# A change to a kernel

A Trainium2 kernel in Tile for eight cores. Each change is traced through the code before it is run; then its result is given, and at the end why.

## The inputs

From the reference program:

~~~python
kernel_name = 'mk_seq_postln_d1_jaxref_r8_38d937'
~~~

The reference program's inputs, by name, type and shape, before any split over the cores:

~~~text
L0_attn_u: bfloat16 [4, 1024, 128]
L0_attn_W_in: bfloat16 [256, 128]
L0_attn_log_lambda: bfloat16 [256]
L0_attn_W_out: bfloat16 [128, 256]
L0_attn_D: bfloat16 [128]
L0_ffn_ln1_w: bfloat16 [128]
L0_ffn_ln2_w: bfloat16 [128]
L0_ffn_Wq: bfloat16 [128, 128]
L0_ffn_bq: bfloat16 [128]
L0_ffn_Wk: bfloat16 [128, 32]
L0_ffn_bk: bfloat16 [32]
L0_ffn_Wv: bfloat16 [128, 32]
L0_ffn_bv: bfloat16 [32]
L0_ffn_qn_w: bfloat16 [8]
L0_ffn_kn_w: bfloat16 [8]
L0_ffn_Wg: bfloat16 [8, 8]
L0_ffn_bg: bfloat16 [8]
L0_ffn_Wo: bfloat16 [128, 128]
L0_ffn_bo: bfloat16 [128]
L0_ffn_Wr: bfloat16 [128, 8]
L0_ffn_br: bfloat16 [8]
L0_ffn_W1: bfloat16 [8, 128, 512]
L0_ffn_b1: bfloat16 [8, 512]
L0_ffn_W2: bfloat16 [8, 256, 128]
L0_ffn_b2: bfloat16 [8, 128]
~~~

## The kernel

This version passes the check below.

~~~python
import numpy as np
import ml_dtypes
import concourse.bass as bass
from concourse import mybir
BF = mybir.dt.bfloat16
F32 = mybir.dt.float32
I32 = mybir.dt.int32
ACTF = mybir.ActivationFunctionType
ALU = mybir.AluOpType
P = 128
NEG = -1.0e30
FILL = 368
LIM = 60.0
LIM_BITS = int(np.float32((LIM / 8.0 ** 0.5) ** 0.5).view(np.int32))
def input_shard_spec():
    return {"L0_attn_u": (("core_a", "core_b"), None, None)}
def _tables():
    inv_freq = 1.0 / 10000.0 ** (np.arange(0, 8, 2, dtype=np.float64) / 8.0)
    rope = np.zeros((2, P, 4, 2, 3, 8), np.float32)
    p = np.arange(P)
    for par in range(2):
        for c in range(4):
            toks = [128 * (2 * c + p // 64) + 64 * par + p % 64]
            for b in range(2):
                half = np.where(p < 64, par, 1 - par)
                toks.append(128 * (2 * c + b) + 64 * half + p % 64)
            for h in range(3):
                f = toks[h][:, None] * inv_freq[None, :]
                rope[par, :, c, 0, h, :] = np.concatenate([np.cos(f), np.cos(f)], 1)
                rope[par, :, c, 1, h, :] = np.concatenate([-np.sin(f), np.sin(f)], 1)
    kmask = np.zeros((2, P, 1), np.float32)
    kmask[0, 64:] = 1.0
    bdmask = (p[:, None] // 8 == p[None, :] // 8).astype(np.float32)
    rep = (np.arange(8)[:, None] == p[None, :] % 8).astype(np.float32)
    return rope, kmask, bdmask, rep
def kernel(tc, ins, outs):
    nc = tc.nc
    bf = ml_dtypes.bfloat16
    rope_np, kmask_np, bd_np, rep_np = _tables()
    rk_np = np.concatenate([rope_np.reshape(2, P, 192), kmask_np], 2)
    rope_d = nc.inline_tensor(rk_np.astype(bf), "rope_c")
    bd_d = nc.inline_tensor(bd_np.astype(bf), "bd_c")
    rep_d = nc.inline_tensor(rep_np.astype(bf), "rep_c")
    u, W_in, ll, W_out, D = (ins["L0_attn_" + n] for n in ("u", "W_in", "log_lambda", "W_out", "D"))
    (ln1_w, ln2_w, Wq, bq, Wk, bk, Wv, bv, qn_w, kn_w, Wg, bg, Wo, bo, Wr, br, W1, b1, W2, b2) = (
        ins["L0_ffn_" + n]
        for n in "ln1_w ln2_w Wq bq Wk bk Wv bv qn_w kn_w Wg bg Wo bo Wr br W1 b1 W2 b2".split()
    )
    out = outs[0]
    E_ = mybir.EngineType
    V, S, G, T = nc.vector, nc.scalar, nc.gpsimd, nc.tensor
    def col(ap):
        return ap[:].unsqueeze(1)
    def row(ap, n=P):
        return ap[:].partition_broadcast(n)
    with (
        tc.sbuf_pool(name="const", bufs=1) as cp,
        tc.sbuf_pool(name="work", bufs=2) as wp,
        tc.sbuf_pool(name="pt", bufs=4) as pp,
        tc.psum_pool(name="ps_s", bufs=2) as ps_s,
        tc.psum_pool(name="ps_a", bufs=1) as ps_a,
        tc.psum_pool(name="ps_m", bufs=3) as ps_m,
    ):
        def mm(o, l, r, start=True, stop=True, **k):
            return T.matmul(o, l, r, start=start, stop=stop, skip_group_check=True, **k)
        def psm(shape, dt=F32):
            return ps_m.tile(shape, dt, name="psm", tag="psm")
        def ct(shape, dt, name):
            return cp.tile(shape, dt, name=name)
        u_nat = ct([P, 8, P], BF, "u_nat")
        uv = u[0].rearrange("(b p) d -> p b d", p=P)
        win_nat = ct([P, 2, P], BF, "win_nat")
        wout_nat = ct([P, P, 2], BF, "wout_nat")
        llt = ct([P, 2], BF, "llt")
        Dt = ct([P, 1], BF, "Dt")
        l1 = ct([P, 2], BF, "l1")
        wqkv_n = ct([P, 192], BF, "wqkv_n")
        bqkv = ct([P, 192], BF, "bqkv")
        wqk = ct([P, 2, 8], BF, "wqk")
        rk = ct([P, 193], BF, "rk")
        sm8 = ct([8, 12], BF, "sm8")
        eyeb = ct([P, P], BF, "eyeb")
        eye = ct([P, P], F32, "eye")
        onec = ct([P, 1], BF, "onec")
        epsc = ct([P, 3], F32, "epsc")
        qpd = ct([P, 4, 4, 128], BF, "qpd")
        kpd = ct([P, 8, 128], BF, "kpd")
        vaug = ct([P, 8, 4, 9], BF, "vaug")
        lam = ct([P, 2], F32, "lam")
        oml = ct([P, 2], F32, "oml")
        el = ct([P, 2], F32, "el")
        winT = ct([P, 256], BF, "winT")
        uT = ct([P, 4, 2, 2, 64], BF, "uT")
        xs = [ct([P, 4, 2, 2, 64], BF, f"xs{h}") for h in range(2)]
        KT = ct([P, 8, 4, P], BF, "KT")
        Q4 = ct([P, 4, 4, P], BF, "Q4")
        x1b = ct([P, 4, P], F32, "x1b")
        x1s = ct([P, 4, P], F32, "x1s")
        rope = ct([P, 4, 2, 24, 8], BF, "rope")
        w8 = ct([P, 8], F32, "w8")
        woc = ct([P, 2, P], BF, "woc")
        wot = ct([P, 2, P], F32, "wot")
        wom = ct([P, 2], F32, "wom")
        Df = ct([P, 2], F32, "Df")
        dc = ct([P, P], BF, "dc")
        l1f = ct([P, 2], F32, "l1f")
        wqkv = ct([P, 192], BF, "wqkv")
        rep = ct([8, P], BF, "rep")
        bdm = ct([P, P], BF, "bdm")
        bo_b = ct([P, P], BF, "bo_b")
        wo_n = ct([P, P], BF, "wo_n")
        wr_n = ct([P, 8], BF, "wr_n")
        br_b = ct([P, 8], BF, "br_b")
        w1 = ct([P, 8, 512], BF, "w1")
        w2 = ct([P, 8, 2, P], BF, "w2")
        b1p = ct([16, 512], BF, "b1p")
        b2p = ct([16, P], BF, "b2p")
        one1 = ct([P, 1], F32, "one1")
        wmax = ct([1, 1], F32, "wmax")
        tri = ct([P, 2, P], F32, "tri")
        smax = ct([P, 4, 16], F32, "smax")
        wz = ct([P, 512], BF, "wz")
        wgr = ct([8, 16, 8], BF, "wgr")
        wgbd = ct([P, P], BF, "wgbd")
        bgn = ct([P, 1], F32, "bgn")
        wrf = ct([P, 8], F32, "wrf")
        gather = [ct([P, 8, P], BF, f"gather{c}") for c in range(4)]
        mine = [ct([P, P], BF, f"mine{c}") for c in range(4)]
        rkv = rk[:, 0:192].rearrange("p (c t h d) -> p c t h d", c=4, t=2, h=3)
        kpv = kpd[:].rearrange("p b (g r) -> p b g r", g=4)
        qpv = qpd[:].rearrange("p c j (g r) -> p c (j g) r", g=4)
        spar = nc.gpsimd.partition_id() % 2
        tpar = nc.tensor.partition_id() % 2
        tpar = nc.tensor.snap(tpar)
        toth = nc.tensor.snap(1 - tpar)
        def half(t, c, sel):
            return t[:, c, :, bass.ds(sel, 1), :]
        def loads():
            D_ = nc.sync.dma_start
            D_(out=u_nat[:, 0:2, :], in_=uv[:, 0:2, :])
            nc.scalar.dma_start(out=wqk[:, 1, :], in_=row(kn_w))
            D_(out=wqk[:, 0, :], in_=row(qn_w))
            nc.scalar.dma_start(out=llt[:], in_=ll[:].rearrange("(p h) -> p h", h=2))
            D_(out=win_nat[:], in_=W_in[:, :].rearrange("(p h) d -> p h d", h=2))
            S.preload_act_table_set("natural_log_exp_and_others")
            D_(out=wout_nat[:], in_=W_out[:, :].rearrange("d (p h) -> d p h", h=2))
            nc.gpsimd.dma_start(
                out=rk[:], in_=rope_d[bass.ds(spar, 1), :, :].rearrange("o p a -> (o p) a"),
            )
            G.memset(qpd[:, 2:4], 0.0)
            D_(out=Dt[:], in_=col(D))
            D_(out=u_nat[:, 2:4, :], in_=uv[:, 2:4, :])
            D_(out=wqkv_n[:, 0:128], in_=Wq[:, :])
            D_(out=wqkv_n[:, 128:160], in_=Wk[:, :])
            D_(out=wqkv_n[:, 160:192], in_=Wv[:, :])
            D_(out=l1[:, 0:1], in_=col(ln1_w))
            D_(out=u_nat[:, 4:6, :], in_=uv[:, 4:6, :])
            D_(out=bqkv[:, 0:128], in_=row(bq))
            D_(out=bqkv[:, 128:160], in_=row(bk))
            D_(out=bqkv[:, 160:192], in_=row(bv))
            D_(out=u_nat[:, 6:8, :], in_=uv[:, 6:8, :])
            D_(out=sm8[:, 2:3], in_=col(bg))
            D_(out=sm8[:, 3:11], in_=Wg[:, :])
            D_(out=rep[:], in_=rep_d[:, :])
            D_(out=bdm[:], in_=bd_d[:, :])
            D_(out=l1[:, 1:2], in_=col(ln2_w))
            D_(out=bo_b[:], in_=row(bo))
            D_(out=wo_n[:], in_=Wo[:, :])
            D_(out=wr_n[:], in_=Wr[:, :])
            D_(out=br_b[:], in_=row(br))
            D_(out=w1[:], in_=W1[:, :, :].rearrange("e d f -> d e f"))
            D_(out=w2[:], in_=W2[:, :, :].rearrange("e (h f) d -> f e h d", h=2))
            D_(out=b1p[0:8, :], in_=b1[:, :])
            D_(out=b2p[8:16, :], in_=b2[:, :])
        def expand_rope(c):
            for t in range(2):
                wr_ = wp.tile([P, 1, 8], F32, name="wr_")
                G.tensor_tensor(wr_[:, 0, :], rkv[:, c, t, 0, :], w8[:], ALU.mult)
                G.tensor_copy(rope[:, c, t, 0:16, :], wr_[:].to_broadcast([P, 16, 8]))
            for t in range(2):
                G.tensor_copy(
                    rope[:, c, t, 16:24, :].rearrange("p (b g) d -> p b g d", b=2),
                    rkv[:, c, t, 1:3, :].unsqueeze(2).to_broadcast([P, 2, 4, 8]),
                )
        heads = {}
        def head_in(c):
            pt = psm([P, 1024], BF)
            for b in range(2):
                T.transpose(pt[:, 128 * b : 128 * b + 128], u_nat[:, 2 * c + b, :], eyeb[:])
            S.activation(uT[:, c].rearrange("p a b c -> p (a b c)"), pt[:, 0:256], ACTF.Copy)
        def head_proj(c):
            heads[c] = up = ps_s.tile([P, 2, 256], F32, name="hd", tag="sps")
            for h in range(2):
                mm(up[:, h, :], winT[:, 128 * h : 128 * h + 128], uT[:, c].rearrange("p a b c -> p (a b c)"))
        def head_out(c):
            up = cp.tile([P, 2, 256], F32, name=f"up{c}")
            S.activation(up[:], heads[c][:], ACTF.Copy)
            heads[c] = up
        def scan(c, h):
            up = heads[c]
            init = 0.0 if c == 0 else xs[h][:, c - 1, 1, 1, 63:64]
            V.tensor_tensor_scan(
                xs[h][:, c].rearrange("p a b c -> p (a b c)"),
                lam[:, h : h + 1].to_broadcast([P, 256]),
                up[:, h, :], init, ALU.mult, ALU.add,
            )
        def prep(c, lite=False):
            yield 1
            zc = psm([P, 512])
            zcv = zc[:, 0:256].rearrange("p (b s i) -> p b s i", b=2, s=2)
            sels = ((0, tpar), (1, toth))
            for s_, sel in sels:
                mm(zcv[:, :, s_, :], dc[:], half(uT, c, sel), start=(s_ == 0), stop=False)
                mm(zcv[:, :, s_, :], eyeb[:], half(uT, c, sel), start=False, stop=False)
            for h in range(2):
                for s_, sel in sels:
                    mm(zcv[:, :, s_, :], woc[:, h, :], half(xs[h], c, sel), start=False, stop=(h == 1))
            yield 1
            z32 = wp.tile([P, 2, 2, 64], F32, name="z32")
            zv = z32[:].rearrange("p a b c -> p (a b c)")
            if c < 2:
                S.activation(zv, zc[:, 0:256], ACTF.Copy)
            else:
                V.tensor_copy(zv, zc[:, 0:256])
            yield 0
            zof = wp.tile([P, 2, 64], F32, name="zof")
            zcb = wp.tile([P, 3, 2, 64], BF, name="zcb")
            zcv2 = zcb[:].rearrange("p k b i -> p k (b i)")
            zsq = wp.tile([P, 3, 2, 64], BF, name="zsq")
            zsv = zsq[:].rearrange("p k b i -> p k (b i)")
            V.tensor_copy(zcb[:, 0:2].rearrange("p k b i -> p (k b i)"), zv)
            if c < 2:
                S.activation(zsq[:, 0:2].rearrange("p k b i -> p (k b i)"), zv, ACTF.Square)
            else:
                V.tensor_tensor(zsq[:, 0:2].rearrange("p k b i -> p (k b i)"), zv, zv, ALU.mult)
            V.tensor_copy(zcb[:, 2], zcb[:, 0:2, 0, :])
            G.tensor_copy(zof[:], z32[:, :, 0, :])
            yield 1
            G.tensor_copy(zsq[:, 2], zsq[:, 0:2, 0, :])
            qk = zc
            st = zc[:, 256:259]
            zo = zc[:, 260:388]
            for b in range(2):
                mm(st[:, b : b + 1], zsv[:, b], onec[:])
            for b in range(2):
                o = qk[:, 128:256].rearrange("p (t b n) -> p b t n", t=2, b=2)[:, b]
                mm(o, zcv2[:, b], wqkv[:, 128:192].rearrange("p (t n) -> p t n", t=2))
            mm(qk[:, 0:128], zcv2[:, 2], wqkv[:, 0:128])
            mm(st[:, 2:3], zsv[:, 2], onec[:])
            yield 1
            vv = wp.tile([P, 4], F32, name="vv")
            S.activation(vv[:, 0:3], st, ACTF.Ln, scale=1.0 + 1e-6, bias=epsc[:, 0:1])
            av = wp.tile([P, 4], F32, name="av")
            S.activation(av[:, 0:3], vv[:, 0:3], ACTF.Exp, scale=-0.5)
            S.activation(vv[:, 3:4], st[:, 2:3], ACTF.Ln, bias=epsc[:, 1:2])
            S.activation(av[:, 3:4], vv[:, 3:4], ACTF.Exp, scale=-0.5)
            yield 0
            X = wp.tile([P, 192], BF, name="X")
            V.scalar_tensor_tensor(X[:, 0:128], qk[:, 0:128], av[:, 2:3], bqkv[:, 0:128], ALU.mult, ALU.add)
            for b in range(2):
                V.scalar_tensor_tensor(
                    X[:, 128 + 32 * b : 160 + 32 * b], qk[:, 128 + 32 * b : 160 + 32 * b], av[:, b : b + 1],
                    bqkv[:, 128:160], ALU.mult, ALU.add,
                )
            sq = wp.tile([P, 192], BF, name="sq")
            V.tensor_tensor(sq[:], X[:], X[:], ALU.mult)
            t1 = wp.tile([P, 192], BF, name="t1")
            V.tensor_tensor(t1[:], X[:], rope[:, c, 0].rearrange("p h d -> p (h d)"), ALU.mult)
            ss = wp.tile([P, 24], F32, name="ss")
            V.tensor_reduce(ss[:], sq[:].rearrange("p (h d) -> p h d", d=8), mybir.AxisListType.X, ALU.add)
            for b in range(2):
                V.scalar_tensor_tensor(
                    vaug[:, 2 * c + b, :, 0:8],
                    qk[:, 192 + 32 * b : 224 + 32 * b].rearrange("p (g d) -> p g d", d=8), av[:, b : b + 1],
                    bqkv[:, 160:192].rearrange("p (g d) -> p g d", d=8), ALU.mult, ALU.add,
                )
            yield 1
            if not lite:
                T.transpose(zo, zof[:].rearrange("p b i -> p (b i)"), eye[:])
            yield 1
            S.activation(ss[:], ss[:], ACTF.Ln, scale=1.0 / 8, bias=epsc[:, 2:3])
            rr = wp.tile([P, 24], F32, name="rr")
            S.activation(rr[:], ss[:], ACTF.Exp, scale=-0.5)
            t2 = wp.tile([P, 192], BF, name="t2")
            t2v = t2[:].rearrange("p (h a d) -> p h a d", a=2, d=4)
            Xv = X[:].rearrange("p (h a d) -> p h a d", a=2, d=4)
            rv = rope[:, c, 1].rearrange("p h (a d) -> p h a d", a=2)
            for a in range(2):
                V.tensor_tensor(t2v[:, :, a, :], Xv[:, :, 1 - a, :], rv[:, :, a, :], ALU.mult)
            V.tensor_tensor(t1[:], t1[:], t2[:], ALU.add)
            yield 0
            V.tensor_tensor(
                kpv[:, 2 * c : 2 * c + 2, :, 0:8],
                t1[:, 128:192].rearrange("p (b g d) -> p b g d", b=2, d=8),
                rr[:, 16:24].rearrange("p (b g) -> p b g", b=2).unsqueeze(3).to_broadcast([P, 2, 4, 8]),
                ALU.mult,
            )
            V.tensor_tensor(
                qpd[:, c].rearrange("p j (g r) -> p j g r", g=4)[:, :, :, 0:8],
                t1[:, 0:128].rearrange("p (g j d) -> p j g d", j=4, d=8),
                rr[:, 0:16].rearrange("p (g j) -> p j g", j=4).unsqueeze(3).to_broadcast([P, 4, 4, 8]),
                ALU.mult,
            )
            if c and not lite:
                V.tensor_scalar(x1s[:, c, :], zo, av[:, 3:4], None, ALU.mult)
            yield 1
            tk = psm([P, 1024], BF)
            tq = ps_s.tile([P, 2, 512], F32, name="tq", tag="sps")[:, 0, :].bitcast(BF) if c == 0 else tk[:, 256:768]
            for b in range(2):
                T.transpose(tk[:, 128 * b : 128 * b + 128], kpd[:, 2 * c + b, :], eyeb[:])
            for j in range(4):
                T.transpose(tq[:, 128 * j : 128 * j + 128], qpd[:, c, j, :], eyeb[:])
            yield 1
            for g in range(4):
                r = slice(32 * g, 32 * g + 32)
                V.tensor_copy(KT[r, 2 * c : 2 * c + 2, g, :], tk[r, 0:256].rearrange("p (b k) -> p b k", b=2))
            if c == 0:
                S.activation(Q4[:, c].rearrange("p j q -> p (j q)"), tq[:, 0:512], ACTF.Copy)
            else:
                V.tensor_copy(Q4[:, c].rearrange("p j q -> p (j q)"), tq[:, 0:512])
            if c == 0 and not lite:
                V.tensor_scalar(x1s[:, c, :], zo, av[:, 3:4], None, ALU.mult)
            yield 1
        units = [(c, kb, gp) for c in range(4) for kb in range(2 * c + 2) for gp in range(2)]
        accs, prs, Os, spss = {}, {}, {}, {}
        def score(i):
            c, kb, gp = units[i]
            q0 = 64 if kb == 2 * c + 1 else 0
            sps = spss[i] = ps_s.tile([P, 2, 4, P], F32, name="sps", tag="sps")
            for gi in range(2):
                mm(sps[:, gi, :, q0:128], KT[:, kb, 2 * gp + gi, :], Q4[:, c, :, q0:128])
        def score_bound():
            V.tensor_reduce(wmax[:], wqk[0:1].rearrange("p a b -> p (a b)"), mybir.AxisListType.X, ALU.max,
                            apply_absolute_value=True)
        def big_scores():
            v = nc.values_load(wmax[:].bitcast(I32), engines=[E_.PE, E_.Activation, E_.DVE, E_.Pool])
            return v > LIM_BITS
        def row_max(c):
            for j in range(4):
                for b in range(c + 1):
                    t = ps_s.tile([P, 2, 4, P], F32, name="smx", tag="sps")
                    for k in range(2):
                        mm(t[:, k], Q4[:, c, j, :], KT[:, 2 * b + k, :, :])
                    if b == c:
                        V.tensor_tensor(t[:], t[:], tri[:].unsqueeze(2).to_broadcast([P, 2, 4, P]), ALU.add)
                    V.tensor_reduce(
                        smax[:, b, 4 * j : 4 * j + 4], t[:].rearrange("p b g k -> p g b k"), mybir.AxisListType.XY, ALU.max,
                    )
            V.tensor_reduce(
                qpv[:, c, :, 8], smax[:, 0 : c + 1, :].rearrange("p b h -> p h b"), mybir.AxisListType.X, ALU.max, negate=True,
            )
        def expo(i):
            c, kb, gp = units[i]
            q0 = 64 if kb == 2 * c + 1 else 0
            sps = spss.pop(i)
            pr = prs[i] = pp.tile([P, 2, 4, P], BF, name="pr")
            S.activation(
                pr[:].rearrange("p a j q -> p (a j) q")[:, :, q0:128],
                sps[:].rearrange("p a j q -> p (a j) q")[:, :, q0:128],
                ACTF.Exp,
            )
            if kb >= 2 * c:
                dq = pr[0:64].rearrange("p a j q -> p (a j) q")[:, :, q0 : q0 + 64]
                G.affine_select(
                    dq, dq, pattern=[[0, 8], [1, 64]], compare_op=ALU.is_ge, fill=0.0, base=0,
                    channel_multiplier=-1,
                )
        def weigh(i):
            c, kb, gp = units[i]
            q0 = 64 if kb == 2 * c + 1 else 0
            pr = prs.pop(i)
            if c not in accs:
                accs[c] = ps_a.tile([P, 512], F32, name="acc", tag="acc")
            acc = accs[c][:, 0:144].rearrange("p (h d) -> p h d", d=9)
            last = kb == 2 * c + 1
            for gi in range(2):
                g = 2 * gp + gi
                for j in range(4):
                    mm(
                        acc[q0:128, 4 * g + j, :], pr[:, gi, j, q0:128], vaug[:, kb, g, :],
                        start=(kb == 0 and g == 0 and j == 0), stop=last,
                    )
            if FILL and not (last and gp == 1):
                mm(accs[c][:, 144 : 144 + FILL], eyeb[:], wz[:, 0:FILL], start=False, stop=False)
            if last and gp == 1:
                rden = wp.tile([P, 16], F32, name="rden")
                V.reciprocal(rden[:], acc[:, :, 8])
                O = Os[c] = wp.tile([P, 16, 8], BF, name="O")
                V.tensor_tensor(O[:], acc[:, :, 0:8], rden[:].unsqueeze(2).to_broadcast([P, 16, 8]), ALU.mult)
        def post(c):
            O = Os.pop(c)
            tail = c == 3
            pa = psm([P, 512])
            oT_ = pa[:, 0:64].bitcast(BF)
            T.transpose(oT_, O[:].rearrange("p h d -> p (h d)"), eyeb[:])
            G.tensor_tensor(x1b[:, c, :], x1s[:, c, :], bo_b[:], ALU.add)
            yield 1
            OT = wp.tile([P, P], BF, name="OT")
            V.tensor_copy(OT[:], oT_)
            yield 1
            gp_ = pa[:, 128:256]
            mm(gp_, wgbd[:], OT[:])
            xT = psm([P, 512])[:, 0:128] if tail else pa[:, 0:128]
            if tail:
                mm(xT, x1b[:, c, :], eye[:], start=True, stop=False)
            yield 1
            tg = wp.tile([P, P], F32, name="tg")
            S.activation(tg[:], gp_, ACTF.Exp, bias=bgn[:], scale=-1.0)
            S.activation(tg[:], tg[:], ACTF.Ln, bias=1.0)
            S.activation(tg[:], tg[:], ACTF.Exp, scale=-1.0)
            og = wp.tile([P, P], BF, name="og")
            V.tensor_tensor(og[:], tg[:], OT[:], ALU.mult)
            yield 1
            if not tail:
                mm(xT, x1b[:, c, :], eye[:], start=True, stop=False)
            mm(xT, wo_n[:], og[:], start=False, stop=True)
            ao = pa[:, 256:384]
            mm(ao, og[:], wo_n[:])
            yield 1
            xTf = wp.tile([P, P], F32, name="xTf")
            S.activation(xTf[:], xT, ACTF.Copy)
            x2 = wp.tile([P, P], F32, name="x2")
            V.tensor_tensor(x2[:], ao, x1b[:, c, :], ALU.add)
            junk = wp.tile([P, P], F32, name="junk")
            ms = wp.tile([P, 1], F32, name="ms")
            V.tensor_tensor_reduce(
                out=junk[:], in0=x2[:], in1=x2[:], op0=ALU.mult, op1=ALU.add, scale=1.0 / P, scalar=1e-6,
                accum_out=ms[:],
            )
            xTb = wp.tile([P, P], BF, name="xTb")
            V.tensor_scalar(xTb[:], xTf[:], l1f[:, 1:2], None, ALU.mult)
            yield 1
            lg = pa[:, 384:392]
            mm(lg, xTf[:], wrf[:])
            r2 = wp.tile([P, 1], F32, name="r2")
            lm = wp.tile([P, 1], F32, name="lm")
            s2 = wp.tile([P, 1], F32, name="s2")
            S.activation(lm[:], ms[:], ACTF.Ln)
            S.activation(r2[:], lm[:], ACTF.Exp, scale=-0.5)
            S.activation(s2[:], lm[:], ACTF.Exp, scale=0.5)
            x12 = wp.tile([P, P], F32, name="x12")
            G.tensor_tensor(x12[:], x1s[:, c, :], x2[:], ALU.add)
            yield 1
            lgs = wp.tile([P, 8], F32, name="lgs")
            V.scalar_tensor_tensor(lgs[:], lg, r2[:], br_b[:], ALU.mult, ALU.add)
            mx = wp.tile([P, 1], F32, name="mx")
            V.tensor_reduce(mx[:], lgs[:], mybir.AxisListType.X, ALU.max)
            eq = wp.tile([P, 8], F32, name="eq")
            V.tensor_scalar(eq[:], lgs[:], mx[:], None, ALU.is_ge)
            cnt = wp.tile([P, 8], F32, name="cnt")
            V.tensor_tensor_scan(cnt[:], one1[:].to_broadcast([P, 8]), eq[:], 0.0, ALU.mult, ALU.add)
            oh = wp.tile([P, 16], BF, name="oh")
            V.scalar_tensor_tensor(oh[:, 0:8], cnt[:], 1.0, eq[:], ALU.is_equal, ALU.mult)
            V.tensor_scalar(oh[:, 8:16], oh[:, 0:8], r2[:], None, ALU.mult)
            yield 1
            mk = wp.tile([P, 8, P], BF, name="mk")
            hm = wp.tile([P, 8, P], BF, name="hm")
            if tail:
                mbs = ps_s.tile([P, 2, 4, P], F32, name="mbs", tag="sps")
                mb = [mbs[:, 0], mbs[:, 1]]
            else:
                mb = [None, None]
            def mask(i):
                if not tail:
                    t = psm([P, 4, P])
                    mb[i] = t[:]
                for e in range(4):
                    k = 8 + 4 * i + e
                    mm(mb[i][:, e, :], oh[:, k : k + 1].to_broadcast([P, P]), eyeb[:])
            def mask_out(i):
                if i == 0:
                    S.activation(mk[:, 4 * i : 4 * i + 4, :], mb[i], ACTF.Copy)
                else:
                    V.tensor_copy(mk[:, 4 * i : 4 * i + 4, :], mb[i])
            def mask_in(i):
                V.tensor_tensor(
                    hm[:, 4 * i : 4 * i + 4, :], mk[:, 4 * i : 4 * i + 4, :],
                    xTb[:].unsqueeze(1).to_broadcast([P, 4, P]), ALU.mult,
                )
            oT = pa[:, 400:464].bitcast(BF)
            T.transpose(oT[0:16, :], oh[:], eyeb[:])
            mask(0)
            yield 1
            mask_out(0)
            ohT = wp.tile([16, P], BF, name="ohT")
            V.tensor_copy(ohT[:], oT[0:16, :])
            mask_in(0)
            yield 1
            mask(1)
            yield 1
            mask_out(1)
            mask_in(1)
            yield 1
            uu = psm([P, 4, P])
            def up_(e):
                for f in range(4):
                    mm(uu[:, f, :], w1[:, e, 128 * f : 128 * f + 128], hm[:, e, :],
                       start=(e == 0 and f == 0), stop=False)
            for e in range(8):
                up_(e)
                if e in (1, 3, 5):
                    yield 1
            for f in (2, 3, 0, 1):
                mm(uu[:, f, :], b1p[:, 128 * f : 128 * f + 128], ohT[:], start=False, stop=True)
            yy = pa[:, 0:128]
            mm(yy, ohT[:], b2p[:], start=True, stop=False)
            yield 1
            tt = wp.tile([P, 2, P], F32, name="tt")
            S.activation(tt[:], uu[:, 2:4, :], ACTF.Exp, scale=-1.0)
            S.activation(tt[:], tt[:], ACTF.Ln, bias=1.0)
            S.activation(tt[:], tt[:], ACTF.Exp, scale=-1.0)
            act = wp.tile([P, 2, P], BF, name="act")
            V.tensor_tensor(act[:], tt[:], uu[:, 0:2, :], ALU.mult)
            am = wp.tile([P, 2, 8, P], BF, name="am")
            for h in range(2):
                V.tensor_tensor(
                    am[:, h], mk[:], act[:, h, :].unsqueeze(1).to_broadcast([P, 8, P]), ALU.mult
                )
                yield 1
                for e in range(8):
                    mm(yy, am[:, h, e, :], w2[:, e, h, :], start=False, stop=(h == 1 and e == 7))
            yield 1
            z2 = wp.tile([P, P], F32, name="z2")
            V.scalar_tensor_tensor(z2[:], yy, s2[:], x12[:], ALU.mult, ALU.add)
            bs = wp.tile([P, 6], F32, name="bs")
            V.bn_stats(bs[:], z2[:])
            mv = wp.tile([P, 2], F32, name="mv")
            V.bn_aggr(mv[:], bs[:])
            yield 1
            rf = wp.tile([P, 1], F32, name="rf")
            S.activation(rf[:], mv[:, 1:2], ACTF.Ln, bias=epsc[:, 1:2])
            S.activation(rf[:], rf[:], ACTF.Exp, scale=-0.5)
            yield 1
            V.tensor_scalar(mine[c][:], z2[:], mv[:, 0:1], rf[:], ALU.subtract, ALU.mult)
            send(c)
        ov = out[:, :, :].rearrange("b (c h s i) d -> c h i b s d", c=4, h=2, s=2)
        def send(c):
            with tc.collective(replica_groups=[list(range(8))], shared_outs=[gather[c][:]], sems=1) as cc:
                (recv,) = cc.sems
                inc = cc.remote_dma_broadcast_einops(gather[c][:], mine[c][:], remote_sem=recv, repeat="R p f -> S p R f")
                cc.wait_inc(recv, inc, acquire=[gather[c][:]])
            for h in range(2):
                for s_ in range(2):
                    (nc.sync, nc.scalar if c == 3 else nc.sync)[s_].dma_start(
                        out=ov[c, h, :, :, s_, :],
                        in_=gather[c][64 * h : 64 * h + 64].rearrange("p (b s) d -> p b s d", s=2)[:, :, s_, :],
                    )
        def late_weights():
            pt = psm([P, 512])
            V.tensor_copy(wgr[:], sm8[:, 3:11].unsqueeze(1).to_broadcast([8, 16, 8]))
            mm(pt[:, 0:128], rep[:], wgr[:].rearrange("p a b -> p (a b)"))
            mm(pt[:, 128:129], rep[:], sm8[:, 2:3])
            V.tensor_tensor(wgbd[:], pt[:, 0:128], bdm[:], ALU.mult)
            V.tensor_scalar(bgn[:], pt[:, 128:129], -1.0, None, ALU.mult)
            V.tensor_copy(l1f[:, 1:2], l1[:, 1:2])
            V.tensor_scalar(wrf[:], wr_n[:], l1f[:, 1:2], None, ALU.mult)
        def warm(k):
            t = psm([P, 512])
            for _ in range(k):
                mm(t[:], eyeb[:], wz[:])
        def step(g, n=1):
            for _ in range(n):
                next(g, None)
        def advance(g):
            while next(g, 1) == 0:
                pass
        def first():
            pt = psm([P, 1024], BF)
            for h in range(2):
                T.transpose(pt[:, 128 * h : 128 * h + 128], win_nat[:, h, :], eyeb[:])
            V.tensor_copy(winT[:], pt[:, 0:256])
            S.activation(el[:], llt[:], ACTF.Exp, scale=-1.0)
            S.activation(
                KT[:, 0:4].rearrange("p b g k -> p b (g k)"), wz[:].unsqueeze(1).to_broadcast([P, 4, 512]), ACTF.Copy,
            )
            V.tensor_scalar_add(el[:], el[:], 1.0)
            V.reciprocal(lam[:], el[:])
            V.tensor_scalar(oml[:], lam[:], -1.0, 1.0, ALU.mult, ALU.add)
            head_proj(0)
            pt = psm([P, 1024], BF)
            for h in range(2):
                T.transpose(pt[:, 128 * h : 128 * h + 128], wout_nat[:, :, h], eyeb[:])
            for h in range(2):
                S.activation(wot[:, h, :], pt[:, 128 * h : 128 * h + 128], ACTF.Copy, scale=oml[:, h : h + 1],
                             accum_out=wom[:, h : h + 1])
            scan(0, 0)
            V.tensor_copy(Df[:, 0:1], Dt[:])
            V.tensor_scalar(Df[:, 1:2], Dt[:], 1.0 / P, 1.0 / P, ALU.mult, ALU.add)
            V.tensor_scalar(dc[:], eye[:], Df[:, 0:1], Df[:, 1:2], ALU.mult, ALU.subtract)
            scan(0, 1)
            V.tensor_scalar(wom[:], wom[:], 1.0 / P, None, ALU.mult)
            for h in range(2):
                V.tensor_scalar(woc[:, h, :], wot[:, h, :], wom[:, h : h + 1], None, ALU.subtract)
        def masks():
            for c in range(4):
                for h in range(2):
                    G.memset(qpv[64 * h : 64 * h + 64, c, :, 9 + 2 * c + h], NEG)
            G.memset(kpv[:, :, :, 8], 1.0)
            for b in range(8):
                G.tensor_copy(kpv[:, b, :, 9 + b], rk[:, 192:193].to_broadcast([P, 4]))
            G.memset(vaug[:, :, :, 8], 1.0)
        def w8_():
            G.tensor_tensor(w8[:], wqk[:, 0, :], wqk[:, 1, :], ALU.mult)
            G.tensor_scalar(w8[:], w8[:], 8.0 ** -0.5, None, ALU.mult)
        def wqkv_():
            V.tensor_copy(l1f[:, 0:1], l1[:, 0:1])
            V.tensor_scalar(wqkv[:], wqkv_n[:], l1f[:, 0:1], None, ALU.mult)
        def take_max():
            first()
            masks()
            w8_()
            wqkv_()
            G.memset(KT[:, 4:8], 0.0)
            G.memset(tri[:], 0.0)
            G.affine_select(tri[:, 0, 0:64], tri[:, 0, 0:64], pattern=[[-1, 64]], compare_op=ALU.is_ge, fill=NEG,
                            base=0, channel_multiplier=1)
            G.affine_select(tri[:, 1, 0:64], tri[:, 1, 0:64], pattern=[[-1, 64]], compare_op=ALU.is_ge, fill=NEG,
                            base=-64, channel_multiplier=1)
            G.memset(tri[0:64, 1, 64:128], NEG)
            for c in range(4):
                if c:
                    head_in(c)
                    head_proj(c)
                    for h in range(2):
                        scan(c, h)
                expand_rope(c)
                for _ in prep(c, lite=True):
                    pass
                row_max(c)
        with tc.manual_schedule(engines={E_.PE, E_.Activation, E_.DVE, E_.Pool}):
            W = (2, 1, 2, 2, 2)
            V.memset(eyeb[:], 0.0)
            G.affine_select(eyeb[:], eyeb[:], pattern=[[-1, P]], compare_op=ALU.not_equal, fill=1.0, base=0,
                            channel_multiplier=1)
            V.memset(onec[:], 1.0 / P)
            for k, e in enumerate((1e-11, 1e-5, 1e-6)):
                V.memset(epsc[:, k : k + 1], e)
            V.memset(one1[:], 1.0)
            V.memset(wz[:], 0.0)
            V.memset(b1p[:], 0.0)
            V.memset(b2p[:], 0.0)
            loads()
            V.tensor_copy(eye[:], eyeb[:])
            V.memset(kpd[:], 0.0)
            V.memset(qpd[:, 0:2], 0.0)
            score_bound()
            head_in(0)
            big = big_scores()
            with tc.If(big):
                take_max()
            first()
            head_in(1)
            warm(2)
            head_proj(1)
            masks()
            w8_()
            expand_rope(0)
            pr_ = [prep(c) for c in range(4)]
            p0, p1 = pr_[0], pr_[1]
            head_in(2)
            step(p0, 2)
            wqkv_()
            scan(1, 0)
            step(p0, 2)
            head_proj(2)
            expand_rope(1)
            step(p0)
            head_out(2)
            step(p0)
            scan(1, 1)
            head_in(3)
            step(p0)
            step(p1, 3)
            head_proj(3)
            step(p0, 2)
            step(p1)
            step(p0)
            step(p1)
            step(p0)
            step(p1)
            head_out(3)
            step(p0)
            G.memset(KT[:, 4:8], 0.0)
            expand_rope(2)
            expand_rope(3)
            n = len(units)
            gens = [(0, p1), (2, pr_[2]), (11, pr_[3])]
            begin = {0: 6, 1: 17, 2: 28}
            score(0)
            for i in range(n):
                c = units[i][0]
                if i == 4:
                    late_weights()
                live = [g for t, g in gens if i >= t]
                expo(i)
                if i + 1 < n:
                    if units[i + 1][0] != c:
                        step(pr_[c + 1], 20)
                    score(i + 1)
                for g in live:
                    advance(g)
                if i >= 2:
                    weigh(i - 2)
                    k = units[i - 2][0]
                    if k != units[i - 1][0]:
                        gens.append((begin[k], post(k)))
                if i in (0, 1, 4, 5):
                    scan(2 + i // 4, i % 2)
                for g in live:
                    advance(g)
            weigh(n - 2)
            weigh(n - 1)
            for t, g in gens:
                step(g, 60)
            step(post(3), 60)
~~~

## The check

Each version is built for the chip and then run in the instruction-level simulator with its race detector on. The run must end, and the outputs must be finite and agree with the reference within bounds. A version can fail by a data race, a semaphore race, a deadlock, NaN or inf, wrong values, a read of memory that it has not written, or a refusal by the build. The simulator fills memory that was never written with NaN and refuses most reads of bytes that still belong to an earlier tile. Tile gives a tile its slot at its first write; tiles of one tag take their slots in the order in which the code first writes them, while other ready work may be reordered; a deadlock over slots is found when the kernel is built. The race detector takes semaphore waits and drains, with what follows from them, as order. Queue order serves between TensorE's matmuls and transposes, except in the row-tile case below; on another engine it does not order a compute instruction's write after an earlier compute instruction's read, whatever the distance. It also counts as data races, when nothing orders them, two engines on one PSUM bank and 32-partition quadrant, reads included; two matmuls from different row tiles of one tiling mode into one bank and quadrant; and two Pool instructions in which different Q7 cores both read or both write the same 16 partitions, the cores being counted from each operand's start partition. A wait on an engine's compute instruction covers its earlier compute instructions. Most reads of SBUF or PSUM bytes last written under another tensor's name are refused, padding included.

## Change 1, to the kernel above

~~~diff
--- before.py
+++ after.py
@@ -205,7 +205,7 @@
                 up[:, h, :], init, ALU.mult, ALU.add,
             )
         def prep(c, lite=False):
-            yield 1
+            yield 0
             zc = psm([P, 512])
             zcv = zc[:, 0:256].rearrange("p (b s i) -> p b s i", b=2, s=2)
             sels = ((0, tpar), (1, toth))
@@ -254,7 +254,8 @@
             S.activation(av[:, 0:3], vv[:, 0:3], ACTF.Exp, scale=-0.5)
             S.activation(vv[:, 3:4], st[:, 2:3], ACTF.Ln, bias=epsc[:, 1:2])
             S.activation(av[:, 3:4], vv[:, 3:4], ACTF.Exp, scale=-0.5)
-            yield 0
+            yield 1
+            yield 2
             X = wp.tile([P, 192], BF, name="X")
             V.scalar_tensor_tensor(X[:, 0:128], qk[:, 0:128], av[:, 2:3], bqkv[:, 0:128], ALU.mult, ALU.add)
             for b in range(2):
@@ -277,10 +278,6 @@
             yield 1
             if not lite:
                 T.transpose(zo, zof[:].rearrange("p b i -> p (b i)"), eye[:])
-            yield 1
-            S.activation(ss[:], ss[:], ACTF.Ln, scale=1.0 / 8, bias=epsc[:, 2:3])
-            rr = wp.tile([P, 24], F32, name="rr")
-            S.activation(rr[:], ss[:], ACTF.Exp, scale=-0.5)
             t2 = wp.tile([P, 192], BF, name="t2")
             t2v = t2[:].rearrange("p (h a d) -> p h a d", a=2, d=4)
             Xv = X[:].rearrange("p (h a d) -> p h a d", a=2, d=4)
@@ -288,7 +285,13 @@
             for a in range(2):
                 V.tensor_tensor(t2v[:, :, a, :], Xv[:, :, 1 - a, :], rv[:, :, a, :], ALU.mult)
             V.tensor_tensor(t1[:], t1[:], t2[:], ALU.add)
-            yield 0
+            yield 1
+            yield 2
+            S.activation(ss[:], ss[:], ACTF.Ln, scale=1.0 / 8, bias=epsc[:, 2:3])
+            rr = wp.tile([P, 24], F32, name="rr")
+            S.activation(rr[:], ss[:], ACTF.Exp, scale=-0.5)
+            yield 1
+            yield 2
             V.tensor_tensor(
                 kpv[:, 2 * c : 2 * c + 2, :, 0:8],
                 t1[:, 128:192].rearrange("p (b g d) -> p b g d", b=2, d=8),
@@ -323,6 +326,7 @@
             yield 1
         units = [(c, kb, gp) for c in range(4) for kb in range(2 * c + 2) for gp in range(2)]
         accs, prs, Os, spss = {}, {}, {}, {}
+        busy = []
         def score(i):
             c, kb, gp = units[i]
             q0 = 64 if kb == 2 * c + 1 else 0
@@ -380,7 +384,9 @@
                         acc[q0:128, 4 * g + j, :], pr[:, gi, j, q0:128], vaug[:, kb, g, :],
                         start=(kb == 0 and g == 0 and j == 0), stop=last,
                     )
-            if FILL and not (last and gp == 1):
+            if busy:
+                busy.clear()
+            elif not (last and gp == 1):
                 mm(accs[c][:, 144 : 144 + FILL], eyeb[:], wz[:, 0:FILL], start=False, stop=False)
             if last and gp == 1:
                 rden = wp.tile([P, 16], F32, name="rden")
@@ -408,6 +414,8 @@
             S.activation(tg[:], gp_, ACTF.Exp, bias=bgn[:], scale=-1.0)
             S.activation(tg[:], tg[:], ACTF.Ln, bias=1.0)
             S.activation(tg[:], tg[:], ACTF.Exp, scale=-1.0)
+            yield 1
+            yield 2
             og = wp.tile([P, P], BF, name="og")
             V.tensor_tensor(og[:], tg[:], OT[:], ALU.mult)
             yield 1
@@ -427,9 +435,10 @@
                 out=junk[:], in0=x2[:], in1=x2[:], op0=ALU.mult, op1=ALU.add, scale=1.0 / P, scalar=1e-6,
                 accum_out=ms[:],
             )
+            yield 1
+            yield 2
             xTb = wp.tile([P, P], BF, name="xTb")
             V.tensor_scalar(xTb[:], xTf[:], l1f[:, 1:2], None, ALU.mult)
-            yield 1
             lg = pa[:, 384:392]
             mm(lg, xTf[:], wrf[:])
             r2 = wp.tile([P, 1], F32, name="r2")
@@ -441,6 +450,7 @@
             x12 = wp.tile([P, P], F32, name="x12")
             G.tensor_tensor(x12[:], x1s[:, c, :], x2[:], ALU.add)
             yield 1
+            yield 2
             lgs = wp.tile([P, 8], F32, name="lgs")
             V.scalar_tensor_tensor(lgs[:], lg, r2[:], br_b[:], ALU.mult, ALU.add)
             mx = wp.tile([P, 1], F32, name="mx")
@@ -477,6 +487,8 @@
                     hm[:, 4 * i : 4 * i + 4, :], mk[:, 4 * i : 4 * i + 4, :],
                     xTb[:].unsqueeze(1).to_broadcast([P, 4, P]), ALU.mult,
                 )
+            yield 2
+            yield 2
             oT = pa[:, 400:464].bitcast(BF)
             T.transpose(oT[0:16, :], oh[:], eyeb[:])
             mask(0)
@@ -484,21 +496,22 @@
             mask_out(0)
             ohT = wp.tile([16, P], BF, name="ohT")
             V.tensor_copy(ohT[:], oT[0:16, :])
+            yield 1
+            mask(1)
+            yield 1
             mask_in(0)
-            yield 1
-            mask(1)
-            yield 1
             mask_out(1)
             mask_in(1)
             yield 1
             uu = psm([P, 4, P])
             def up_(e):
+                busy.append(0)
                 for f in range(4):
                     mm(uu[:, f, :], w1[:, e, 128 * f : 128 * f + 128], hm[:, e, :],
                        start=(e == 0 and f == 0), stop=False)
             for e in range(8):
                 up_(e)
-                if e in (1, 3, 5):
+                if e < 7:
                     yield 1
             for f in (2, 3, 0, 1):
                 mm(uu[:, f, :], b1p[:, 128 * f : 128 * f + 128], ohT[:], start=False, stop=True)
@@ -509,17 +522,30 @@
             S.activation(tt[:], uu[:, 2:4, :], ACTF.Exp, scale=-1.0)
             S.activation(tt[:], tt[:], ACTF.Ln, bias=1.0)
             S.activation(tt[:], tt[:], ACTF.Exp, scale=-1.0)
+            yield 1
+            yield 2
+            yield 2
             act = wp.tile([P, 2, P], BF, name="act")
             V.tensor_tensor(act[:], tt[:], uu[:, 0:2, :], ALU.mult)
             am = wp.tile([P, 2, 8, P], BF, name="am")
-            for h in range(2):
+            def am_(h):
                 V.tensor_tensor(
                     am[:, h], mk[:], act[:, h, :].unsqueeze(1).to_broadcast([P, 8, P]), ALU.mult
                 )
-                yield 1
+            def down(h):
+                busy.append(0)
                 for e in range(8):
                     mm(yy, am[:, h, e, :], w2[:, e, h, :], start=False, stop=(h == 1 and e == 7))
-            yield 1
+            am_(0)
+            yield 1
+            yield 2
+            am_(1)
+            down(0)
+            yield 1
+            yield 2
+            down(1)
+            yield 1
+            yield 2
             z2 = wp.tile([P, P], F32, name="z2")
             V.scalar_tensor_tensor(z2[:], yy, s2[:], x12[:], ALU.mult, ALU.add)
             bs = wp.tile([P, 6], F32, name="bs")
@@ -527,10 +553,12 @@
             mv = wp.tile([P, 2], F32, name="mv")
             V.bn_aggr(mv[:], bs[:])
             yield 1
+            yield 2
             rf = wp.tile([P, 1], F32, name="rf")
             S.activation(rf[:], mv[:, 1:2], ACTF.Ln, bias=epsc[:, 1:2])
             S.activation(rf[:], rf[:], ACTF.Exp, scale=-0.5)
             yield 1
+            yield 2
             V.tensor_scalar(mine[c][:], z2[:], mv[:, 0:1], rf[:], ALU.subtract, ALU.mult)
             send(c)
         ov = out[:, :, :].rearrange("b (c h s i) d -> c h i b s d", c=4, h=2, s=2)
@@ -560,7 +588,8 @@
                 mm(t[:], eyeb[:], wz[:])
         def step(g, n=1):
             for _ in range(n):
-                next(g, None)
+                while next(g, 1) == 2:
+                    pass
         def advance(g):
             while next(g, 1) == 0:
                 pass
@@ -684,8 +713,8 @@
             expand_rope(2)
             expand_rope(3)
             n = len(units)
-            gens = [(0, p1), (2, pr_[2]), (11, pr_[3])]
-            begin = {0: 6, 1: 17, 2: 28}
+            gens = [(3, pr_[2]), (6, pr_[3])]
+            begin = {0: 6, 1: 14, 2: 26}
             score(0)
             for i in range(n):
                 c = units[i][0]
@@ -695,8 +724,10 @@
                 expo(i)
                 if i + 1 < n:
                     if units[i + 1][0] != c:
-                        step(pr_[c + 1], 20)
+                        step(pr_[c + 1], 40)
                     score(i + 1)
+                if i < 4:
+                    step(p1, 2)
                 for g in live:
                     advance(g)
                 if i >= 2:
@@ -704,12 +735,18 @@
                     k = units[i - 2][0]
                     if k != units[i - 1][0]:
                         gens.append((begin[k], post(k)))
-                if i in (0, 1, 4, 5):
-                    scan(2 + i // 4, i % 2)
+                if i < 4:
+                    step(p1)
+                if i in (2, 3, 4, 5):
+                    scan(i // 2 + 1, i % 2)
                 for g in live:
                     advance(g)
             weigh(n - 2)
             weigh(n - 1)
-            for t, g in gens:
-                step(g, 60)
-            step(post(3), 60)
+            last = gens[-1][1]
+            p3 = post(3)
+            for _ in range(40):
+                step(p3)
+                advance(last)
+            step(p3, 60)
+            step(last, 60)
~~~

### Trace

1. The diff, in order.
- `prep`: the first `yield 1` becomes `yield 0`. More 1s and 2s follow, and t2/t1 (wp) move ahead of `rr`.
- `busy`: a Python list that gates the filler matmul into `accs[c][:, 144:512]`.
- `post`: added 2-yields; `xTb` moved; `mask(1)` (psm) issued before `mask_in(0)`; a yield after each `up_`; `am_`/`down` split.
- `step` skips 2s; `advance` is unchanged.
- `gens` is now `[(3, pr_[2]), (6, pr_[3])]`, and `begin` is 6/14/26.
- The main loop steps `p1` explicitly, moves the scans to i = 2..5 with `scan(i // 2 + 1, i % 2)`, and has a new ending that pairs post(3) with post(2).

2. Step counts before the loop. The new `prep` stops `step` at: start, zc matmuls, z32, zcb/zsq, st/qk matmuls, vv/av, X, t2/t1, rr, kpd/qpd, tk, KT/Q4. That is 12 stops, the 2s being skipped. The calls on `p0` total 2+2+1+1+1+2+1+1+1 = 12, so `p0` reaches its KT and Q4 copies before `score(0)`. `p1` gets 3+1+1+1 = 6 and rests after vv/av. Trips 0 and 1 give it three more each, so it ends at i = 1. `score(4)` at i = 3 reads `KT[:, 0..3]` and `Q4[:, 1]` after that. This closes.

3. Moved t2/t1 and rr. t2 reads X and `rope[:, c, 1]`, both issued earlier; `ss` is reduced in the X part and normalised later; `rr` is written before the kpd multiply. Nothing there is read before its write. `take_max` exhausts each lite generator, so new yield values do not matter to it.

4. psm slots (three). Does the interleaving need a fourth?
- At i = 3 pr_[2] takes zc2. At i = 4 `late_weights` takes one and frees it. At i = 6 pr_[3] takes zc3 and post(0) takes pa0: three held.
- At i = 8 pr_[2] issues its last zc2 read (x1s) and then takes tk, one out and one in. pr_[3] does the same at i = 11.
- post(0) reaches mask(0) at i = 13, with pa0 and one mask tile held. Its uu spans about i = 15 to 20, when `act` is issued. post(1) takes pa1 at i = 14 and its first mask tile at i = 21, after uu is freed. Three again.
- At the end, post(2) leaves trip 39 between its 2-yields, holding pa2 and uu2. In the closing loop, pass 1 takes pa3 and pass 2 issues post(2)'s `act`, the last reader of uu2. Pass 3 takes the separate xT tile. Three.
No slot cycle appears.

5. Work tags with two buffers. pr_[2] and pr_[3] are the only preps live together, and at most two posts overlap (post(0) ends around i = 25, before post(2) begins at 26; post(1) before post(3)). The split `am_`/`down` keeps each `am[:, h]` written before its matmuls. `mask(1)` before `mask_in(0)` touches distinct tiles.

6. `busy`: `accs[c]` columns 144..511 receive only filler and are never read. Skipping some fillers changes no value; the first acc matmul still has `start=True`.

7. Scans. `i in (2, 3, 4, 5)` gives scan(2,0), scan(2,1), scan(3,0), scan(3,1). Their inputs, `heads[2]` and `heads[3]`, were copied out before the loop, and the initial values come from scan(1,·) and scan(2,·). The scans themselves are well ordered.

8. Are the scans ahead of their readers? pr_[3] starts at i = 6, after scan(3,1) at i = 5, which closes. pr_[2] starts at i = 3. Trip 3 in order: `expo(3)`; `step(pr_[1], 40)`, already exhausted; `score(4)`; `step(p1, 2)`, nothing; then the first `for g in live: advance(g)`. `live` holds pr_[2], since 3 >= 3. Then come weigh(1), `step(p1)`, scan(2,1), and the second `advance`.

9. The first `advance` of trip 3: `while next(g, 1) == 0`. The first `next` returns the new `yield 0`, so the loop calls again. That runs the zc segment, including `mm(zcv[:, :, s_, :], woc[:, h, :], half(xs[h], c, sel), ...)` for h = 0 and h = 1 with c = 2. `half` takes `xs[1][:, 2, :, sel, :]`. The old `yield 1` would have stopped the first call before these matmuls.

10. Who wrote `xs[1][:, 2]` by then? scan(0,1) fills chunk 0 in `first`, scan(1,1) chunk 1, and scan(2,0) at i = 2 fills `xs[0]` only. scan(2,1) is issued later in trip 3. No memset covers xs. The only other writer is `scan(c, h)` in `take_max`, under `tc.If(big)`, taken only when a qn_w or kn_w magnitude exceeds sqrt(60/sqrt(8)) ≈ 4.6. Ordinary norm weights do not.

11. Could the scheduler or a dependency put the scan first? The block is a manual schedule over PE and DVE, and dependencies follow trace order. The read precedes the write, so the pair becomes a write after a read: the scan waits for the matmul. xs[1] has its slot from scan(0,1), so the build has no cause to stop, and the const pool has one buffer per name, so no earlier tile lies there. The matmul reads chunk 2 of xs[1] as it was at start: never written, NaN in the simulator. Order makes this certain, not a race.

12. Weighing. Slots, work tags, yields of `post` and the filler gate close. The certain fault is the h = 1 matmul of pr_[2] at trip 3, which reads `xs[1][:, 2]` one scan too early. The forecast is a read of unwritten memory, met at that matmul; the same event could be reported as NaN on the way. The version would escape only if the drawn norm weights took the `take_max` branch.

Verdict before the run: it reads memory that it has not written, or goes out of bounds (chance of passing: 5 in 100).

### Result

The version read memory that it had not written, or went out of bounds.

~~~text
concourse.bass_interp.WorkerFailure: Worker process crashed during simulation: 1 (exit code 1), 2 (exit code 1), 3 (exit code 1), 4 (exit code 1), 5 (exit code 1), 6 (exit code 1), 7 (exit code 1), 8 (exit code 1)
Worker 1 raised RuntimeError: Attempt to read data for sbuf tensor xs1_136 (id: 30) accessed memory that's uninitialized
(The other workers' errors are in this exception's `raised`, and on stderr.)
~~~

## Trying a fix

Steps 9 and 10 of the trace found it: `xs1_136` in the message is `xs[1]`, whose chunk 2 the h = 1 matmul of `pr_[2]` reads in trip 3 before scan(2,1). The repair must start `pr_[2]` after that scan; its entry in `gens` does so and keeps `yield 0`.

~~~diff
--- before.py
+++ after.py
@@ -714,5 +714,5 @@
             expand_rope(3)
             n = len(units)
-            gens = [(3, pr_[2]), (6, pr_[3])]
+            gens = [(4, pr_[2]), (6, pr_[3])]
             begin = {0: 6, 1: 14, 2: 26}
             score(0)
~~~

From trip 4, `pr_[2]` reads chunk 2 after both of its scans; `pr_[3]` from trip 6 already follows scan(3,1). The new risk is psm slots: zc2, zc3 and pa0 are three at trip 6, and tk2 replaces zc2 in trip 9. `pr_[2]` ends in trip 10, before `score(12)` in trip 11. Later posts keep their trips. A fault hidden behind the first read remains possible, but none shows in the count. Chance of passing: 88 in 100.

The patched version passed the check.

The run confirms that the read of `xs[1]` is cured and that no second fault showed; the patched version was not run on a chip. Starting `pr_[2]` at trip 4 puts `scan(2,1)` before the zc matmuls and keeps `yield 0`. It gives up the overlap of `pr_[2]` with trip 3. The code shows another place to mend: `yield 1` at the start of `prep` would hold the matmuls until the second `advance` of trip 3, which follows `scan(2,1)`. So the try's "must start `pr_[2]` after that scan" is too strict: only the zc matmuls have to come after it.

## Why change 1 failed

The rule that decides comes from the check: a matmul's read of memory that the kernel has not written fails. Before the change these lines were protected twice. Both scans of chunk 2 were issued in trips 0 and 1, ahead of the start of `pr_[2]` at trip 2, and the leading `yield 1` stopped the first `advance` short of the matmuls. By the code, a chip (not run) would multiply whatever bytes lay in `xs[1]` into `zc`, so it is harmed too.

The trace in hindsight. The forecast was right. Steps 8 to 10 decided it, and the patched version, which changes only the start trip of `pr_[2]`, passes.

False steps:
- Step 1, "a yield after each `up_`": `if e < 7` yields after seven of the eight; the bias matmuls directly follow e = 7.
- Step 2, "`score(4)` at i = 3 reads `KT[:, 0..3]`": unit 4 has kb = 0, so it reads `KT[:, 0]`.
- Step 5, "pr_[2] and pr_[3] are the only preps live together": `p0` and `p1` also interleave before the loop; two work buffers still suffice.

The message settles step 12's doubt: the early read met unwritten bytes, so `take_max` had not filled them, and it surfaced as an uninitialized read, not as NaN.

To carry over. When a generator's leading yield is changed so that one call runs further, or its start trip or its producer's trip moves, replay that trip in issue order and check that every producer is issued before the first call that now reaches the read.
